# A change to a kernel

A Trainium2 kernel in Tile for eight cores. Each change is traced through the code before it is run; then its result is given, and at the end why.

## The inputs

From the reference program:

~~~python
kernel_name = 'mk_recurrent_d1_jaxref_r8_7c90e2'
~~~

The reference program's inputs, by name, type and shape, before any split over the cores:

~~~text
L0_attn_x: bfloat16 [4, 1024, 256]
L0_attn_q_w: bfloat16 [256, 256]
L0_attn_q_b: bfloat16 [256]
L0_attn_k_w: bfloat16 [256, 256]
L0_attn_k_b: bfloat16 [256]
L0_attn_v_w: bfloat16 [256, 256]
L0_attn_v_b: bfloat16 [256]
L0_attn_o_w: bfloat16 [256, 256]
L0_attn_o_b: bfloat16 [256]
L0_ffn_gate_w: bfloat16 [256, 8]
L0_ffn_fc1_w: bfloat16 [8, 256, 256]
L0_ffn_fc1_b: bfloat16 [8, 256]
L0_ffn_fc2_w: bfloat16 [8, 256, 256]
L0_ffn_fc2_b: bfloat16 [8, 256]
L0_ffn_alpha: bfloat16 [8]
~~~

## The kernel

This version passes the check below. Parts that the changes do not touch are left out, as marked.

~~~python
from contextlib import ExitStack
import concourse.bass as bass
from concourse import mybir
F32 = mybir.dt.float32
BF16 = mybir.dt.bfloat16
U32 = mybir.dt.uint32
ACTF = mybir.ActivationFunctionType
ALU = mybir.AluOpType
ENG = mybir.EngineType
AX = mybir.AxisListType
SHIFT = 25.0
HI = 75.0
LO = 68.0
EPS = 1e-5
def input_shard_spec():
    return {"L0_attn_x": (("core_a", "core_b"), None, None)}
def kernel(tc, ins, outs):
    nc = tc.nc
    out = outs[0]
    x = ins["L0_attn_x"]
    with ExitStack() as st:
        st.enter_context(nc.allow_low_precision(reason="bf16 operands, fp32 accumulation"))
        st.enter_context(nc.allow_non_contiguous_dma(reason="small bias loads"))
        sb = st.enter_context(tc.sbuf_pool(name="sb", bufs=1))
# ... lines 25 to 27 left out
        big = st.enter_context(tc.psum_pool(name="big", bufs=3))
        sm = st.enter_context(tc.psum_pool(name="sm", bufs=1))
        dram = st.enter_context(tc.tile_pool(name="dr", bufs=1, space=bass.MemoryType.DRAM))
# ... lines 31 to 33 left out
        xa = sb.tile([128, 8, 256], BF16, name="xa")
        wnat = {n: sb.tile([128, 2, 256], BF16, name=f"w{n}n") for n in "qkvo"}
        qraw = sb.tile([1, 4, 4, 16], BF16, name="qraw")
        kraw = sb.tile([1, 4, 4, 16], BF16, name="kraw")
        vcol = sb.tile([128, 2], BF16, name="vcol")
        obraw = sb.tile([1, 256], BF16, name="obraw")
        qA = sb.tile([128, 4, 4, 32], BF16, name="qA")
        kA = sb.tile([128, 4, 4, 32], BF16, name="kA")
        qR = sb.tile([128, 128], BF16, name="qR")
        kR = sb.tile([128, 128], BF16, name="kR")
        gwt = sb.tile([128, 2, 8], BF16, name="gwt")
        f1 = sb.tile([128, 8, 2, 256], BF16, name="f1")
        f2 = sb.tile([128, 8, 2, 256], BF16, name="f2")
        fb1 = sb.tile([128, 8, 2], BF16, name="fb1")
        alp = sb.tile([128, 8], BF16, name="alp")
# ... lines 49 to 61 left out
        epst = sb.tile([128, 1], F32, name="epst")
        nc.vector.memset(epst[:], EPS)
        dum = sb.tile([128, 1], F32, name="dum")
# ... lines 65 to 80 left out
        )
        def iota(ap, pat, base=0, cm=0):
            nc.gpsimd.iota(ap, pat, base=base, channel_multiplier=cm,
                           allow_small_or_imprecise_dtypes=True)
        pidx = sb.tile([128, 1], F32, name="pidx")
        idc = sb.tile([128, 128], F32, name="idc")
        jlo = sb.tile([128, 128], F32, name="jlo")
        irow = sb.tile([33, 128], F32, name="irow")
        thr = sb.tile([128, 1], F32, name="thr")
        par = sb.tile([128, 8], F32, name="par")
        hsrc = sb.tile([128, 2], F32, name="hsrc")
        wqT = sb.tile([128, 2, 16, 32], BF16, name="wqT")
        wkT = sb.tile([128, 2, 16, 32], BF16, name="wkT")
        VA = sb.tile([128, 8, 16, 32], BF16, name="VA")
        ones = sb.tile([128, 128], BF16, name="ones")
        cmb = sb.tile([128, 4, 32], BF16, name="cmb")
        cT = sb.tile([128, 4, 128], BF16, name="cT")
        fb2 = sb.tile([128, 256], BF16, name="fb2")
        obr = sb.tile([128, 256], BF16, name="obr")
        ident = sb.tile([128, 128], BF16, name="ident")
        hv = sb.tile([128, 1], F32, name="hv")
        perm = sb.tile([128, 128], BF16, name="perm")
        mA = sb.tile([128, 2, 128], BF16, name="mA")
        mB = sb.tile([128, 2, 64], BF16, name="mB")
        iota(pidx[:], [[0, 1]], cm=1)
        iota(idc[:], [[1, 128]])
        iota(jlo[:, 0:64], [[2, 64]])
# ... lines 108 to 111 left out
        warmt = sb.tile([128, 512], BF16, name="warmt")
# ... lines 113 to 131 left out
        for g in range(4):
            iota(thr[32 * g : 32 * g + 32, :], [[0, 1]], cm=4)
        iota(par[:], [[1, 8]])
        nc.gpsimd.memset(ones[:], 1.0)
        nc.gpsimd.memset(cmb[:], 0.0)
        nc.gpsimd.memset(cT[:], 0.0)
        nc.gpsimd.memset(fb2[:], 0.0)
        nc.gpsimd.memset(obr[:], 0.0)
        every = sb.tile([128, 4, 8, 256], BF16, name="every")
# ... lines 141 to 145 left out
        xo = sb.tile([128, 4, 256], BF16, name="xo")
# ... lines 147 to 175 left out
        def mask_consts():
            for b in range(2):
                thb = sb.tile([128, 1], F32, name=f"thb{b}")
                nc.vector.tensor_scalar(out=thb[:], in0=thr[:], scalar1=2.0 * b, scalar2=hv[:],
                                        op0=ALU.add, op1=ALU.add)
                nc.vector.tensor_scalar(out=mB[:, b, :], in0=jlo[:, 0:64], scalar1=thb[:],
                                        scalar2=None, op0=ALU.is_equal)
                nc.vector.tensor_scalar(out=mA[:, b, :], in0=jlo[:], scalar1=thb[:],
                                        scalar2=-1.0e30, op0=ALU.is_gt, op1=ALU.mult)
        sel = sb.tile([128, 2, 32], BF16, name="sel")
        inv = sb.tile([128, 4, 4, 2], F32, name="inv")
        lov = sb.tile([128, 4], F32, name="lov")
        mN = sb.tile([128, 2, 128], BF16, name="mN")
        mpad = sb.tile([128, 4, 4, 32], BF16, name="mpad")
        gm = sb.tile([128, 4, 4], F32, name="gm")
        mx0 = sb.tile([128, 2, 4, 4], F32, name="mx0")
        mx11 = sb.tile([128, 2, 4, 4], F32, name="mx11")
        gsqs = {}
        def guard_memsets():
            nc.gpsimd.memset(sel[:], 0.0)
            for g in range(4):
                nc.gpsimd.memset(sel[32 * g : 32 * g + 32, 0, g : g + 1], 1.0)
            nc.gpsimd.memset(inv[:], 0.0)
            for t in range(1, 4):
                for J in range(2 * t + 2):
                    if (t, J) != (1, 1):
                        lim = HI + SHIFT + max(0, 256 * t - 128 * J - 127)
                        nc.gpsimd.memset(inv[:, t, J // 2, J % 2 : J % 2 + 1], 1.0 / (lim * lim))
            nc.gpsimd.memset(lov[:, 0:1], 0.0)
            nc.gpsimd.memset(lov[:, 1:4], 1.0 / (LO - SHIFT))
            nc.gpsimd.memset(mpad[:], 0.0)
        def guard_consts():
            d1 = sb.tile([128, 2], F32, name="gd1")
            tok = sb.tile([128, 2], F32, name="tok")
            nc.vector.tensor_scalar(out=d1[:, 0:1], in0=thr[:], scalar1=4.0, scalar2=None,
                                    op0=ALU.is_ge)
            nc.vector.tensor_scalar(out=d1[:, 1:2], in0=thr[:], scalar1=64.0, scalar2=d1[:, 0:1],
                                    op0=ALU.is_le, op1=ALU.mult)
            nc.vector.tensor_scalar(out=sel[:, 0], in0=sel[:, 0], scalar1=d1[:, 1:2], scalar2=None,
                                    op0=ALU.mult)
            nc.vector.tensor_scalar(out=sel[:, 1], in0=sel[:, 0], scalar1=-1.0, scalar2=None,
                                    op0=ALU.mult)
            nc.vector.tensor_scalar(out=tok[:, 0:1], in0=pidx[:], scalar1=2.0, scalar2=hv[:],
                                    op0=ALU.mult, op1=ALU.add)
            nc.vector.tensor_scalar(out=tok[:, 1:2], in0=tok[:, 0:1], scalar1=-128.0, scalar2=None,
                                    op0=ALU.add)
            for b in range(2):
                nc.vector.tensor_scalar(out=mN[:, b, :], in0=jlo[:], scalar1=tok[:, b : b + 1],
                                        scalar2=-1.0e30, op0=ALU.is_gt, op1=ALU.mult)
        def guard_sq(t):
            gsq = gsqs[t] = sb.tile([128, 4, 512], BF16, name=f"gsq{t}")
            js = slice(2 * t, 2 * t + 2)
            q = QT[:, :, js, :].rearrange("p t j c -> p t (j c)")
            e = nc.gpsimd
            e.tensor_tensor(out=gsq[:, :, 0:256], in0=q, in1=q, op=ALU.mult)
            e.tensor_tensor(out=gsq[:, :, 256:384], in0=KT[t][:], in1=KT[t][:], op=ALU.mult)
            for j in range(2):
                e.tensor_tensor(
                    out=gsq[:, :, 384 + 64 * j : 448 + 64 * j], in0=QT[:, :, 2 * t + j, 0:64],
                    in1=KT[t][:, :, 64 * j : 64 * j + 64], op=ALU.mult)
        def guard_pe(t):
            gp = sm.tile([128, 4, 128], F32, name="oacc", tag="oacc")
            for s_, a, b in ((0, 0, 3), (1, 3, 4)):
                for T in range(4):
                    nc.tensor.matmul(
                        out=gp[32 * T : 32 * T + 32, a:b, :], lhsT=sel[:, s_, :],
                        rhs=gsqs[t][:, T, 128 * a : 128 * b], start=s_ == 0, stop=True,
                        tile_position=(0, 32 * T), skip_group_check=True)
            nc.vector.tensor_reduce(out=gm[:, t, :], in_=gp[:], axis=AX.X, op=ALU.max)
        def guard_flag():
            cs = sb.tile([128, 38], F32, name="cs")
            c4 = cs[:, 0:32].rearrange("p (t c j) -> p t c j", t=4, c=4)
            bc = [128, 4, 4, 2]
            nc.vector.tensor_tensor(
                out=c4, in0=gm[:, :, 2:3].unsqueeze(3).to_broadcast(bc),
                in1=gm[:, :, 0:2].unsqueeze(1).to_broadcast(bc), op=ALU.mult)
            nc.vector.tensor_tensor(out=c4, in0=c4, in1=inv[:], op=ALU.mult)
            nc.vector.tensor_tensor(out=cs[:, 32:36], in0=gm[:, :, 3], in1=lov[:], op=ALU.mult)
            nc.vector.tensor_reduce(out=cs[:, 36:37], in_=cs[:, 0:36], axis=AX.X, op=ALU.max)
            nc.vector.tensor_reduce(out=cs[:, 37:38], in_=mx11[:, 1], axis=AX.XY, op=ALU.max)
            nc.vector.tensor_scalar(out=cs[:, 37:38], in0=cs[:, 37:38], scalar1=HI + 128.0,
                                    scalar2=None, op0=ALU.is_gt)
            vio = sb.tile([128, 1], BF16, name="vio")
            nc.vector.tensor_scalar(out=vio[:], in0=cs[:, 36:37], scalar1=1.0,
                                    scalar2=cs[:, 37:38], op0=ALU.is_gt, op1=ALU.add)
            fp = sm.tile([1, 1], F32, name="oacc", tag="oacc")
            nc.tensor.matmul(out=fp[:], lhsT=vio[:], rhs=ones[:, 0:1], start=True, stop=True)
            f = sb.tile([1, 1], U32, name="flag")
            nc.vector.tensor_scalar(out=f[:], in0=fp[:], scalar1=1.0, scalar2=None, op0=ALU.min)
            return f
        def max_half(t, J, gp, mx):
            s_ = big.tile([128, 2, 512], F32, name="big", tag="big")
            for T in range(4):
                for g2 in range(2):
                    g = 2 * gp + g2
                    nc.tensor.matmul(
                        out=s_[:, g2, 128 * T : 128 * T + 128],
                        lhsT=KT[t][32 * g : 32 * g + 32, T, :],
                        rhs=QT[32 * g : 32 * g + 32, T, J, :], start=T == 0,
                        stop=T == 3 and J < 2 * t, tile_position=(32 * g, 0),
                        skip_group_check=True)
            if J >= 2 * t:
                for g2 in range(2):
                    nc.tensor.matmul(
                        out=s_[:, g2, :].rearrange("p (t c) -> p t c", t=4), lhsT=ident[:],
                        rhs=mN[:, J - 2 * t, :].unsqueeze(1).to_broadcast([128, 4, 128]),
                        start=False, stop=True, skip_group_check=True)
            nc.vector.tensor_reduce(
                out=mx[:, J, 2 * gp : 2 * gp + 2, :],
                in_=s_[:].rearrange("p g (t c) -> p g t c", t=4), axis=AX.X, op=ALU.max)
        def max_apply(t, mx, kp):
            m = mx[:, 0]
            if t:
                nc.vector.tensor_scalar(out=m, in0=m, scalar1=-256.0 * t, scalar2=None, op0=ALU.add)
            for J in range(1, 2 * t + 2):
                nc.vector.scalar_tensor_tensor(out=m, in0=mx[:, J], scalar=128.0 * J - 256.0 * t,
                                               in1=m, op0=ALU.add, op1=ALU.max)
            nc.vector.tensor_scalar(out=mpad[:, :, :, 18].rearrange("p t g -> p g t"), in0=m,
                                    scalar1=-1.0, scalar2=None, op0=ALU.mult)
            for T in range(4):
                nc.tensor.matmul(out=kp[:, T, :], lhsT=mpad[:, T].rearrange("p g d -> p (g d)"),
                                 rhs=ident[:], start=True, stop=True)
            nc.vector.tensor_tensor(out=KT[t][:], in0=KT[t][:], in1=kp, op=ALU.add)
        def true_max(t):
            nb = 2 * t + 2
            mx = sb.tile([128, nb, 4, 4], F32, name=f"mx{t}")
            for g in range(4):
                for T in range(4):
                    for J in range(0, nb, 4):
                        n = min(4, nb - J)
                        s_ = sm.tile([128, n, 128], F32, name="oacc", tag="oacc")
                        nc.tensor.matmul(
                            out=s_[:], lhsT=KT[t][32 * g : 32 * g + 32, T, :],
                            rhs=QT[32 * g : 32 * g + 32, T, J : J + n, :], start=True, stop=True,
                            tile_position=(32 * g, 0))
                        if J + n == nb:
                            nc.vector.tensor_tensor(out=s_[:, n - 2 : n, :], in0=s_[:, n - 2 : n, :],
                                                    in1=mN[:], op=ALU.add)
                        nc.vector.tensor_reduce(out=mx[:, J : J + n, g, T], in_=s_[:], axis=AX.X,
                                                op=ALU.max)
            kp = sm.tile([128, 4, 128], F32, name="oacc", tag="oacc")
            max_apply(t, mx, kp[:])
        def if_flag(f):
            rv = nc.values_load(f[0:1, 0:1], engines=[ENG.PE, ENG.DVE], min_val=0, max_val=1)
            with tc.If(rv == 1):
                for t in (1, 2, 3):
                    true_max(t)
        CQ = sb.tile([128, 4, 128], F32, name="CQ")
        CK = sb.tile([128, 4, 128], F32, name="CK")
        def cq_ck():
            for A, r, C, tag in ((qA, qR, CQ, "mm"), (kA, kR, CK, "oacc")):
                cp = sm.tile([128, 4, 128], F32, name=tag, tag=tag)
# ... lines 328 to 331 left out
        wvT = sb.tile([128, 2, 256], BF16, name="wvT")
        woT = sb.tile([128, 2, 256], BF16, name="woT")
        def wtrans(n):
            tag = "mm" if n in "qo" else "oacc"
            ps = sm.tile([128, 2, 256], BF16, name=tag, tag=tag)
            for oc in range(2):
                for kc in range(2):
                    nc.tensor.transpose(
                        out=ps[:, kc, oc * 128 : (oc + 1) * 128],
                        in_=wnat[n][:, oc, kc * 128 : (kc + 1) * 128],
                        identity=ident[:],
                    )
            return ps
        def wev(n, ps):
            if n in "qk":
                nc.scalar.activation(
                    out=(wqT if n == "q" else wkT)[:, :, :, 1:17],
                    in_=ps[:].rearrange("p c (h d) -> p c h d", d=16),
                    func=ACTF.Copy, scale=1.0 if n == "q" else 0.25,
                )
            else:
                nc.scalar.activation(out=(wvT if n == "v" else woT)[:], in_=ps[:], func=ACTF.Copy)
        def fold_bias():
            bp = sm.tile([1, 256], F32, name="mm", tag="mm")
            for kc in range(2):
                nc.tensor.matmul(out=bp[:], lhsT=vcol[:, kc : kc + 1], rhs=woT[:, kc, :],
                                 start=kc == 0, stop=kc == 1)
            nc.vector.tensor_tensor(out=obr[0:1, :], in0=bp[:], in1=obraw[:], op=ALU.add)
        xn = sb.tile([128, 8, 256], BF16, name="xn")
        xnT = sb.tile([128, 2, 8, 128], BF16, name="xnT")
        QT = sb.tile([128, 4, 8, 128], BF16, name="QT")
        KT = [sb.tile([128, 4, 128], BF16, name=f"KT{t}") for t in range(4)]
        lnb = {}
        mvs = sb.tile([128, 8, 2], F32, name="mvs")
        def ln_stats(t):
            st6 = lnp.tile([128, 2, 6], F32, name="st6")
            mv = mvs[:, 2 * t : 2 * t + 2, :]
            rs = lnp.tile([128, 2], F32, name="rs")
# ... lines 370 to 383 left out
        def trans(t):
            ps = big.tile([128, 2, 2, 128], F32, name="big", tag="big")
            for kc in range(2):
                for i in range(2):
                    nc.tensor.matmul(
                        out=ps[:, kc, i, :], lhsT=xn[:, 2 * t + i, kc * 128 : (kc + 1) * 128],
                        rhs=perm[:], start=True, stop=True,
                    )
            nc.scalar.activation(out=xnT[:, :, 2 * t : 2 * t + 2, :], in_=ps[:], func=ACTF.Copy)
        qps = {}
        kvs = {}
        def q_mm(t):
            qp = qps[t] = big.tile([128, 4, 256], F32, name="big", tag="big")
            for T in range(4):
                for kc in range(2):
                    nc.tensor.matmul(
                        out=qp[:, T, :], lhsT=wqT[:, kc, 4 * T : 4 * T + 4, :],
                        rhs=xnT[:, kc, 2 * t : 2 * t + 2, :], start=kc == 0, stop=kc == 1,
                    )
        def q_ev(t):
            nc.vector.tensor_tensor(
                out=QT[:, :, 2 * t : 2 * t + 2, :],
                in0=qps[t][:].rearrange("p t (j c) -> p t j c", j=2),
                in1=CQ[:].unsqueeze(2).to_broadcast([128, 4, 2, 128]), op=ALU.add)
        def kv_mm(t):
            kv = kvs[t] = big.tile([128, 2, 512], F32, name="big", tag="big")
            kp = kv[:, 0].rearrange("p (t c) -> p t c", t=4)
            for T in range(4):
                for kc in range(2):
                    nc.tensor.matmul(
                        out=kp[:, T, :], lhsT=wkT[:, kc, 4 * T : 4 * T + 4, :],
                        rhs=xnT[:, kc, 2 * t : 2 * t + 2, 0:64], start=kc == 0, stop=kc == 1,
                    )
            vp = kv[:, 1].rearrange("p (j c) -> p j c", j=2)
            for i in range(2):
                for kc in range(2):
                    nc.tensor.matmul(
                        out=vp[:, i, :], lhsT=xnT[:, kc, 2 * t + i, :], rhs=wvT[:, kc, :],
                        start=kc == 0, stop=kc == 1,
                    )
        def k_ev(t):
            nc.vector.tensor_tensor(
                out=KT[t][:], in0=kvs[t][:, 0].rearrange("p (t c) -> p t c", t=4),
                in1=CK[:], op=ALU.add)
        def v_ev(t):
            nc.scalar.activation(
                out=VA[:, 2 * t : 2 * t + 2, :, 1:17],
                in_=kvs[t][:, 1].rearrange("p (j h d) -> p j h d", j=2, d=16), func=ACTF.Copy)
        def warm(n):
            wp = big.tile([128, 2, 512], F32, name="big", tag="big")
            for i in range(n):
                nc.tensor.matmul(out=wp[:, 0, :], lhsT=warmt[:, 0:128], rhs=warmt[:],
                                 start=True, stop=True)
        xoT = sb.tile([128, 2, 512], BF16, name="xoT")
        G = sb.tile([128, 8, 512], BF16, name="G")
        fb1f = sb.tile([128, 8, 2], F32, name="fb1f")
        def router_pe():
            ps = big.tile([128, 2, 512], F32, name="big", tag="big")
            for kc in range(2):
                for J in range(8):
                    nc.tensor.matmul(
                        out=ps[:, kc, 64 * J : 64 * J + 64],
                        lhsT=xa[:, J, kc * 128 : (kc + 1) * 128], rhs=perm[:, 0:64],
                        start=True, stop=True)
            nc.scalar.activation(out=xoT[:], in_=ps[:], func=ACTF.Copy)
        def router_lg():
            lgp = sm.tile([128, 5, 8], F32, name="mm", tag="mm")
# ... lines 451 to 458 left out
        def gelu_table():
            nc.scalar.activation(out=dum[:], in_=epst[:], func=ACTF.Gelu)
        def fb1c():
            nc.vector.tensor_copy(out=fb1f[:], in_=fb1[:])
        def router_stats():
            mh = sb.tile([128, 2, 8, 2], BF16, name="mh")
            nc.vector.tensor_copy(out=mh[:, 0], in_=mvs[:])
            nc.vector.tensor_tensor(out=mh[:, 1], in0=mvs[:], in1=mh[:, 0], op=ALU.subtract)
            sp = sm.tile([128, 4, 2], F32, name="oacc", tag="oacc")
            mhv = mh[:].rearrange("p s (t b) f -> p s b t f", b=2)
            for s_ in range(2):
                for b in range(2):
                    nc.tensor.matmul(
                        out=sp[64 * b : 64 * b + 64], lhsT=perm[:, 0:64], rhs=mhv[:, s_, b],
                        start=s_ == 0, stop=s_ == 1, tile_position=(0, 64 * b),
                        skip_group_check=True)
            mv2 = sb.tile([128, 4, 2], F32, name="mv2")
            rs2 = sb.tile([128, 4], F32, name="rs2")
            nc.vector.tensor_copy(out=mv2[:], in_=sp[:])
            nc.scalar.activation(out=rs2[:], in_=mv2[:, :, 1], func=ACTF.Sqrt, bias=epst[:])
            return mv2, rs2
        def router_dve(lgp, rst):
            mv2, rs2 = rst
            gs = sb.tile([128, 8], F32, name="gs")
            nc.vector.tensor_copy(out=gs[:], in_=lgp[:, 4, :])
            lg = sb.tile([128, 4, 8], F32, name="lg")
            nmg = sb.tile([128, 4, 8], F32, name="nmg")
            bc = [128, 4, 8]
            nc.vector.reciprocal(out=rs2[:], in_=rs2[:])
            nc.vector.tensor_tensor(out=nmg[:], in0=gs[:].unsqueeze(1).to_broadcast(bc),
                                    in1=mv2[:, :, 0:1].to_broadcast(bc), op=ALU.mult)
            nc.vector.tensor_tensor(out=lg[:], in0=lgp[:, 0:4, :], in1=nmg[:], op=ALU.subtract)
            return lg, rs2, bc
        def router_dve1(r):
            lg, rs2, bc = r
            nc.vector.tensor_tensor(out=lg[:], in0=lg[:],
                                    in1=rs2[:].unsqueeze(2).to_broadcast(bc), op=ALU.mult)
            mx = sb.tile([128, 4, 8], F32, name="mx")
            mi = sb.tile([128, 4, 8], U32, name="mi")
            for t in range(4):
                nc.vector.max(out=mx[:, t, :], in_=lg[:, t, :])
            for t in range(4):
                nc.vector.max_index(out=mi[:, t, :], in_max=mx[:, t, :], in_values=lg[:, t, :])
            mif = sb.tile([128, 4, 2], F32, name="mif")
            nc.vector.tensor_copy(out=mif[:], in_=mi[:, :, 0:2])
            dl = sb.tile([128, 4], F32, name="dl")
            ex = sb.tile([128, 4], F32, name="ex")
            w12 = sb.tile([128, 4, 2], F32, name="w12")
            nc.vector.tensor_tensor(out=dl[:], in0=mx[:, :, 1], in1=mx[:, :, 0], op=ALU.subtract)
            oh = sb.tile([128, 4, 2, 8], F32, name="oh")
            bc4 = [128, 4, 2, 8]
            nc.vector.tensor_tensor(
                out=oh[:], in0=par[:].unsqueeze(1).unsqueeze(1).to_broadcast(bc4),
                in1=mif[:].unsqueeze(3).to_broadcast(bc4), op=ALU.is_equal)
            return lg, oh, dl, ex, w12, bc, bc4
        def router_exp(r):
            nc.scalar.activation(out=r[3][:], in_=r[2][:], func=ACTF.Tanh, scale=0.5)
        def router_dve2(r):
            lg, oh, dl, ex, w12, bc, bc4 = r
            for k in range(2):
                nc.vector.tensor_scalar(out=w12[:, :, k], in0=ex[:], scalar1=k - 0.5, scalar2=0.5,
                                        op0=ALU.mult, op1=ALU.add)
            nc.vector.tensor_tensor(out=oh[:], in0=oh[:],
                                    in1=w12[:].unsqueeze(3).to_broadcast(bc4), op=ALU.mult)
            nc.vector.tensor_tensor(out=lg[:], in0=oh[:, :, 0, :], in1=oh[:, :, 1, :], op=ALU.add)
            nc.vector.tensor_tensor(out=cmb[:, :, 0:8], in0=lg[:],
                                    in1=alp[:].unsqueeze(1).to_broadcast(bc), op=ALU.mult)
        def router_out():
            cps = sm.tile([32, 4, 128], BF16, name="mm", tag="mm")
            for t in range(4):
                nc.tensor.transpose(out=cps[:, t, :], in_=cmb[:, t, :], identity=ident[:])
            nc.vector.tensor_copy(out=cT[0:32], in_=cps[:])
            cd = dram.tile([8, 512], BF16, name="cd")
            nc.sync.dma_start(out=cd[:], in_=cT[0:8].rearrange("p t c -> p (t c)"))
            for e in range(0, 8, 4):
                nc.sync.dma_start(out=G[:, e : e + 4], in_=cd[e : e + 4, :].partition_broadcast(128))
        hT = sb.tile([128, 8, 2, 512], BF16, name="hT")
        def ffn1(e):
            hp = big.tile([128, 2, 512], F32, name="big", tag="big")
            for ic in range(2):
                for kc in range(2):
                    nc.tensor.matmul(
                        out=hp[:, ic, :], lhsT=f1[:, e, kc, ic * 128 : (ic + 1) * 128],
                        rhs=xnT[:, kc, :, 0:64], start=kc == 0, stop=kc == 1,
                    )
            for ic in range(2):
                nc.scalar.activation(out=hT[:, e, ic, :], in_=hp[:, ic, :], func=ACTF.Gelu,
                                     bias=fb1f[:, e, ic : ic + 1])
        def hmul(e):
            (nc.gpsimd if e >= 6 else nc.vector).tensor_tensor(
                out=hT[:, e], in0=hT[:, e], in1=G[:, e].unsqueeze(1).to_broadcast([128, 2, 512]),
                op=ALU.mult)
        gt = sb.tile([128, 4, 256], F32, name="gt")
        def ffn2(a):
            box = {}
            def first(i):
                if i == 0:
                    box["fp"] = sm.tile([128, 2, 256], F32, name="mm", tag="mm")
                nc.tensor.matmul(out=box["fp"][:, i, :], lhsT=cT[:, 2 * a + i, :], rhs=fb2[:],
                                 start=i == 0, stop=False, skip_group_check=True)
            def mid(i, e, ic):
                c = 128 * (2 * a + i)
                nc.tensor.matmul(
                    out=box["fp"][:, i, :], lhsT=hT[:, e, ic, c : c + 128], rhs=f2[:, e, ic, :],
                    start=False, stop=e == 7 and ic == 1, skip_group_check=True)
            def last():
                th = wk.tile([128, 2, 256], F32, name="th")
                nc.scalar.activation(out=th[:], in_=box["fp"][:], func=ACTF.Tanh, scale=0.5)
                nc.vector.scalar_tensor_tensor(out=gt[:, 2 * a : 2 * a + 2, :], in0=th[:],
                                               scalar=1.0, in1=box["fp"][:], op0=ALU.add,
                                               op1=ALU.mult)
            l = [lambda i=i: first(i) for i in range(2)]
            for e in range(8):
                for ic in range(2):
                    for i in range(2):
                        l.append(lambda i=i, e=e, ic=ic: mid(i, e, ic))
            l.append(last)
            return l
# ... lines 577 to 579 left out
        def qk_exp(t, J):
# ... lines 581 to 584 left out
            P = pb.tile([128, 4, 4, 128], BF16, name="P")
            Ps[t, J] = P
            for gp in range(2):
                s = big.tile([128, 2, 512], F32, name="big", tag="big")
# ... lines 589 to 598 left out
                if J >= 2 * t:
                    for b in range(2):
                        for g2 in range(2):
                            g = 2 * gp + g2
                            nc.tensor.matmul(
                                out=s[:, g2, 0 : 4 * w].rearrange(
                                    "p (t c) -> p t c", t=4)[:, :, 0:64],
                                lhsT=mA[32 * g : 32 * g + 32, b, :],
                                rhs=mB[32 * g : 32 * g + 32, b, :].unsqueeze(1).to_broadcast(
                                    [32, 4, 64]),
                                start=False, stop=b == 1,
                                tile_position=(32 * g, 0), skip_group_check=True,
                            )
# ... lines 612 to 615 left out
        def pv(t, J):
            if J == 0:
                oaccs[t] = sm.tile([128, 4, 128], F32, name="oacc", tag="oacc")
            P = Ps.pop((t, J))
            lo = 64 if J == 2 * t + 1 else 0
            for T in range(4):
                for g in range(4):
                    nc.tensor.matmul(
                        out=oaccs[t][32 * g : 32 * g + 32, T, lo:128],
                        lhsT=VA[:, J, 4 * T + g, :], rhs=P[:, g, T, lo:128],
                        start=J == 0 and T == 0, stop=J == 2 * t + 1,
                        tile_position=(0, 32 * g), skip_group_check=True)
        def ev_o(t):
            os_ = wk.tile([128, 4, 128], BF16, name="os")
            nc.vector.tensor_copy(out=os_[:], in_=oaccs[t][:])
            return os_
        def norm(os_, tag):
            tp = sm.tile([128, 4, 4, 32], BF16, name=tag, tag=tag)
# ... lines 634 to 636 left out
            rc = wk.tile([128, 4, 4, 1], F32, name="rc")
            nc.vector.reciprocal(out=rc[:], in_=tp[:, :, :, 0:1])
            at = wk.tile([128, 16, 16], BF16, name="at")
# ... lines 640 to 643 left out
        def trans_o(t, at, tag):
            aps = sm.tile([128, 2, 128], BF16, name=tag, tag=tag)
# ... lines 646 to 649 left out
            aTs[t] = sb.tile([128, 2, 128], BF16, name=f"aT{t}")
            nc.vector.tensor_copy(out=aTs[t][:], in_=aps[:])
        def final(t, n, k):
            sp = sm.tile([128, n, 256], F32, name="mm", tag="mm")
            for i in range(n):
                nc.tensor.matmul(out=sp[:, i, :], lhsT=ones[:], rhs=obr[:], start=i == 0,
                                 stop=False, skip_group_check=True)
                for kc in range(2):
                    nc.tensor.matmul(out=sp[:, i, :], lhsT=aTs[t + i][:, kc, :], rhs=woT[:, kc, :],
                                     start=False, stop=kc == 1, skip_group_check=True)
            ts = slice(t, t + n)
            v = wk.tile([128, n, 256], F32, name="v")
            nc.vector.scalar_tensor_tensor(out=v[:], in0=gt[:, ts, :], scalar=0.5, in1=sp[:],
                                           op0=ALU.mult, op1=ALU.mult)
            ot = sb.tile([128, n, 256], BF16, name=f"ot{t}")
            nc.vector.tensor_tensor(out=ot[:], in0=v[:], in1=xo[:, ts, :], op=ALU.add)
            ev = every[:, ts] if n == 1 else every[:, ts].rearrange("p t r d -> p r t d")
            src = ot[:, 0, :] if n == 1 else ot[:]
            inc = 0
            for i in range(n):
                inc += cc.remote_dma_broadcast_einops(
                    every[:, t + i], ot[:, i, :], remote_sem=cc.sems[k],
                    repeat="R p f -> S p R f")
            cc.wait_inc(cc.sems[k], inc, acquire=[every[:, ts]])
            orr = out[:, :, :].rearrange("b (t p h) d -> t p b (h d)", t=4, p=128, h=2)
            for i in range(n):
                nc.sync.dma_start(
                    out=orr[t + i], in_=every[:, t + i].rearrange("p (b h) d -> p b (h d)", h=2))
# ... lines 678 to 713 left out
        guard_sq(1)
        router_pe()
        rst = router_stats()
        trans(3)
        v_ev(1)
# ... lines 719 to 725 left out
        router_exp(rr)
        kv_mm(2)
        k_ev(2)
        v_ev(2)
        guard_sq(2)
        router_dve2(rr)
        ffn1(1)
        router_out()
        q_mm(3)
        q_ev(3)
        guard_consts()
        ffn1(2)
        kv_mm(3)
        k_ev(3)
        v_ev(3)
        guard_sq(3)
        max_half(1, 1, 0, mx11)
        ffn1(3)
        guard_pe(0)
        max_half(1, 1, 1, mx11)
        po = wtrans("o")
        wev("o", po)
        ffn1(4)
        guard_pe(1)
        fold_bias()
        ffn1(5)
        guard_pe(2)
        ffn1(6)
        hmul(6)
        guard_pe(3)
        ffn1(7)
        fA = guard_flag()
        hmul(7)
        for e in range(2):
            hmul(e)
        fa, fb = ffn2(1), ffn2(0)
        def fill(l, n):
            for _ in range(min(n, len(l))):
                l.pop(0)()
        fill(fa, 8)
        if_flag(fA)
        for e in range(2, 6):
            hmul(e)
        units = [(t, J) for t in (2, 3, 1, 0) for J in range(2 * t + 2)]
        pieces = [(0, J, gp, mx0) for J in range(2) for gp in range(2)]
        nfill = {0: 5, 1: 7, 2: 7, 3: 7, 4: 9, 6: 8, 7: 9, 8: 9, 9: 9}
        pend = []
        done = {}
        todo = []
        for k, (t, J) in enumerate(units):
            qk_exp(t, J)
            pend.append((t, J))
            fill(fa if k < 5 else fb, nfill.get(k, 0))
            if k >= 11 and todo:
# ... lines 780 to 786 left out
                    def n_(tt=tt):
                        done[tt] = norm(done[tt], "mm")
# ... lines 789 to 793 left out
            if 10 <= k < 14:
                max_half(*pieces.pop(0))
            if k == 15:
                kp = big.tile([128, 4, 128], F32, name="big", tag="big")
# ... lines 798 to 802 left out
        at = norm(os_, "oacc")
# ... lines 804 to 806 left out
~~~

## The check

Each version is built for the chip and then run in the instruction-level simulator with its race detector on. The run must end, and the outputs must be finite and agree with the reference within bounds. A version can fail by a data race, a semaphore race, a deadlock, NaN or inf, wrong values, a read of memory that it has not written, or a refusal by the build. The simulator fills memory that was never written with NaN and refuses most reads of bytes that still belong to an earlier tile. Tile gives a tile its slot at its first write; tiles of one tag take their slots in the order in which the code first writes them, while other ready work may be reordered; a deadlock over slots is found when the kernel is built.

## Change 1, to the kernel above

~~~diff
--- before.py
+++ after.py
@@ -100,8 +100,9 @@
         ident = sb.tile([128, 128], BF16, name="ident")
         hv = sb.tile([128, 1], F32, name="hv")
         perm = sb.tile([128, 128], BF16, name="perm")
-        mA = sb.tile([128, 2, 128], BF16, name="mA")
-        mB = sb.tile([128, 2, 64], BF16, name="mB")
+        mA = sb.tile([128, 128], BF16, name="mA")
+        eye = sb.tile([128, 2, 128], BF16, name="eye")
+        r64 = sb.tile([128, 2], F32, name="r64")
         iota(pidx[:], [[0, 1]], cm=1)
         iota(idc[:], [[1, 128]])
         iota(jlo[:, 0:64], [[2, 64]])
@@ -131,6 +132,8 @@
         nc.gpsimd.memset(VA[:, :, :, 17:32], 0.0)
         for g in range(4):
             iota(thr[32 * g : 32 * g + 32, :], [[0, 1]], cm=4)
+        for g in range(2):
+            iota(r64[64 * g : 64 * g + 64, :], [[64, 2]], cm=1)
         iota(par[:], [[1, 8]])
         nc.gpsimd.memset(ones[:], 1.0)
         nc.gpsimd.memset(cmb[:], 0.0)
@@ -175,38 +178,37 @@
                                     scalar2=None, op0=ALU.mult)
         def mask_consts():
             for b in range(2):
-                thb = sb.tile([128, 1], F32, name=f"thb{b}")
-                nc.vector.tensor_scalar(out=thb[:], in0=thr[:], scalar1=2.0 * b, scalar2=hv[:],
-                                        op0=ALU.add, op1=ALU.add)
-                nc.vector.tensor_scalar(out=mB[:, b, :], in0=jlo[:, 0:64], scalar1=thb[:],
+                nc.vector.tensor_scalar(out=eye[:, b, :], in0=idc[:], scalar1=r64[:, b : b + 1],
                                         scalar2=None, op0=ALU.is_equal)
-                nc.vector.tensor_scalar(out=mA[:, b, :], in0=jlo[:], scalar1=thb[:],
-                                        scalar2=-1.0e30, op0=ALU.is_gt, op1=ALU.mult)
+            th2 = sb.tile([128, 1], F32, name="th2")
+            nc.vector.tensor_scalar(out=th2[:], in0=r64[:, 0:1], scalar1=2.0, scalar2=hv[:],
+                                    op0=ALU.mult, op1=ALU.add)
+            nc.vector.tensor_scalar(out=mA[:], in0=jlo[:], scalar1=th2[:], scalar2=-1.0e30,
+                                    op0=ALU.is_gt, op1=ALU.mult)
         sel = sb.tile([128, 2, 32], BF16, name="sel")
-        inv = sb.tile([128, 4, 4, 2], F32, name="inv")
-        lov = sb.tile([128, 4], F32, name="lov")
+        inv = sb.tile([128, 4, 2, 8], F32, name="inv")
+        lov = sb.tile([128, 4, 2], F32, name="lov")
         mN = sb.tile([128, 2, 128], BF16, name="mN")
         mpad = sb.tile([128, 4, 4, 32], BF16, name="mpad")
-        gm = sb.tile([128, 4, 4], F32, name="gm")
+        gm = sb.tile([128, 4, 8], F32, name="gm")
         mx0 = sb.tile([128, 2, 4, 4], F32, name="mx0")
-        mx11 = sb.tile([128, 2, 4, 4], F32, name="mx11")
+        mx11 = sb.tile([128, 2], F32, name="mx11")
         gsqs = {}
         def guard_memsets():
             nc.gpsimd.memset(sel[:], 0.0)
             for g in range(4):
                 nc.gpsimd.memset(sel[32 * g : 32 * g + 32, 0, g : g + 1], 1.0)
             nc.gpsimd.memset(inv[:], 0.0)
-            for t in range(1, 4):
-                for J in range(2 * t + 2):
-                    if (t, J) != (1, 1):
-                        lim = HI + SHIFT + max(0, 256 * t - 128 * J - 127)
-                        nc.gpsimd.memset(inv[:, t, J // 2, J % 2 : J % 2 + 1], 1.0 / (lim * lim))
-            nc.gpsimd.memset(lov[:, 0:1], 0.0)
+            for i in range(2, 8):
+                for J in range(i + 1):
+                    if (i, J) != (2, 1):
+                        lim = HI + SHIFT + max(0, 128 * (i - J) - 127)
+                        nc.gpsimd.memset(inv[:, i // 2, i % 2, J : J + 1], 1.0 / (lim * lim))
+            nc.gpsimd.memset(lov[:, 0], 0.0)
             nc.gpsimd.memset(lov[:, 1:4], 1.0 / (LO - SHIFT))
             nc.gpsimd.memset(mpad[:], 0.0)
         def guard_consts():
             d1 = sb.tile([128, 2], F32, name="gd1")
-            tok = sb.tile([128, 2], F32, name="tok")
             nc.vector.tensor_scalar(out=d1[:, 0:1], in0=thr[:], scalar1=4.0, scalar2=None,
                                     op0=ALU.is_ge)
             nc.vector.tensor_scalar(out=d1[:, 1:2], in0=thr[:], scalar1=64.0, scalar2=d1[:, 0:1],
@@ -215,49 +217,49 @@
                                     op0=ALU.mult)
             nc.vector.tensor_scalar(out=sel[:, 1], in0=sel[:, 0], scalar1=-1.0, scalar2=None,
                                     op0=ALU.mult)
-            nc.vector.tensor_scalar(out=tok[:, 0:1], in0=pidx[:], scalar1=2.0, scalar2=hv[:],
-                                    op0=ALU.mult, op1=ALU.add)
-            nc.vector.tensor_scalar(out=tok[:, 1:2], in0=tok[:, 0:1], scalar1=-128.0, scalar2=None,
-                                    op0=ALU.add)
-            for b in range(2):
-                nc.vector.tensor_scalar(out=mN[:, b, :], in0=jlo[:], scalar1=tok[:, b : b + 1],
-                                        scalar2=-1.0e30, op0=ALU.is_gt, op1=ALU.mult)
         def guard_sq(t):
             gsq = gsqs[t] = sb.tile([128, 4, 512], BF16, name=f"gsq{t}")
             js = slice(2 * t, 2 * t + 2)
             q = QT[:, :, js, :].rearrange("p t j c -> p t (j c)")
-            e = nc.gpsimd
-            e.tensor_tensor(out=gsq[:, :, 0:256], in0=q, in1=q, op=ALU.mult)
+            nc.gpsimd.tensor_tensor(out=gsq[:, :, 0:256], in0=q, in1=q, op=ALU.mult)
+            e = nc.vector if t == 3 else nc.gpsimd
             e.tensor_tensor(out=gsq[:, :, 256:384], in0=KT[t][:], in1=KT[t][:], op=ALU.mult)
             for j in range(2):
                 e.tensor_tensor(
                     out=gsq[:, :, 384 + 64 * j : 448 + 64 * j], in0=QT[:, :, 2 * t + j, 0:64],
                     in1=KT[t][:, :, 64 * j : 64 * j + 64], op=ALU.mult)
         def guard_pe(t):
-            gp = sm.tile([128, 4, 128], F32, name="oacc", tag="oacc")
+            tag = "mm" if t % 2 else "oacc"
+            gp = sm.tile([128, 4, 128], F32, name=tag, tag=tag)
             for s_, a, b in ((0, 0, 3), (1, 3, 4)):
                 for T in range(4):
                     nc.tensor.matmul(
                         out=gp[32 * T : 32 * T + 32, a:b, :], lhsT=sel[:, s_, :],
                         rhs=gsqs[t][:, T, 128 * a : 128 * b], start=s_ == 0, stop=True,
                         tile_position=(0, 32 * T), skip_group_check=True)
-            nc.vector.tensor_reduce(out=gm[:, t, :], in_=gp[:], axis=AX.X, op=ALU.max)
+            nc.vector.tensor_reduce(out=gm[:, t, :], in_=gp[:].rearrange("p a (b c) -> p (a b) c", b=2), axis=AX.X,
+                                    op=ALU.max)
         def guard_flag():
-            cs = sb.tile([128, 38], F32, name="cs")
-            c4 = cs[:, 0:32].rearrange("p (t c j) -> p t c j", t=4, c=4)
-            bc = [128, 4, 4, 2]
+            cs = sb.tile([128, 74], F32, name="cs")
+            q2 = sb.tile([128, 4, 2], F32, name="q2")
+            c4 = cs[:, 0:64].rearrange("p (t b j) -> p t b j", t=4, b=2)
+            bc = [128, 4, 2, 8]
+            nc.vector.tensor_reduce(out=q2[:], in_=gm[:, :, 0:4].rearrange("p t (j b) -> p t j b", b=2),
+                                    axis=AX.X, op=ALU.max)
+            nc.vector.tensor_tensor(out=cs[:, 64:72].rearrange("p (t b) -> p t b", b=2),
+                                    in0=gm[:, :, 6:8], in1=lov[:], op=ALU.mult)
             nc.vector.tensor_tensor(
-                out=c4, in0=gm[:, :, 2:3].unsqueeze(3).to_broadcast(bc),
-                in1=gm[:, :, 0:2].unsqueeze(1).to_broadcast(bc), op=ALU.mult)
+                out=c4, in0=gm[:, :, 4:6].unsqueeze(3).to_broadcast(bc),
+                in1=q2[:].rearrange("p t j -> p (t j)").unsqueeze(1).unsqueeze(1).to_broadcast(bc),
+                op=ALU.mult)
+            nc.vector.tensor_tensor(out=cs[:, 73:74], in0=mx11[:, 0:1], in1=mx11[:, 1:2], op=ALU.max)
             nc.vector.tensor_tensor(out=c4, in0=c4, in1=inv[:], op=ALU.mult)
-            nc.vector.tensor_tensor(out=cs[:, 32:36], in0=gm[:, :, 3], in1=lov[:], op=ALU.mult)
-            nc.vector.tensor_reduce(out=cs[:, 36:37], in_=cs[:, 0:36], axis=AX.X, op=ALU.max)
-            nc.vector.tensor_reduce(out=cs[:, 37:38], in_=mx11[:, 1], axis=AX.XY, op=ALU.max)
-            nc.vector.tensor_scalar(out=cs[:, 37:38], in0=cs[:, 37:38], scalar1=HI + 128.0,
+            nc.vector.tensor_scalar(out=cs[:, 73:74], in0=cs[:, 73:74], scalar1=HI + 128.0,
                                     scalar2=None, op0=ALU.is_gt)
+            nc.vector.tensor_reduce(out=cs[:, 72:73], in_=cs[:, 0:72], axis=AX.X, op=ALU.max)
             vio = sb.tile([128, 1], BF16, name="vio")
-            nc.vector.tensor_scalar(out=vio[:], in0=cs[:, 36:37], scalar1=1.0,
-                                    scalar2=cs[:, 37:38], op0=ALU.is_gt, op1=ALU.add)
+            nc.vector.tensor_scalar(out=vio[:], in0=cs[:, 72:73], scalar1=1.0,
+                                    scalar2=cs[:, 73:74], op0=ALU.is_gt, op1=ALU.add)
             fp = sm.tile([1, 1], F32, name="oacc", tag="oacc")
             nc.tensor.matmul(out=fp[:], lhsT=vio[:], rhs=ones[:, 0:1], start=True, stop=True)
             f = sb.tile([1, 1], U32, name="flag")
@@ -276,20 +278,36 @@
                         skip_group_check=True)
             if J >= 2 * t:
                 for g2 in range(2):
-                    nc.tensor.matmul(
-                        out=s_[:, g2, :].rearrange("p (t c) -> p t c", t=4), lhsT=ident[:],
-                        rhs=mN[:, J - 2 * t, :].unsqueeze(1).to_broadcast([128, 4, 128]),
-                        start=False, stop=True, skip_group_check=True)
+                    r = slice(64 * g2, 64 * g2 + 64)
+                    nc.tensor.matmul(
+                        out=s_[:, g2, :].rearrange("p (t c) -> p t c", t=4),
+                        lhsT=eye[r, J - 2 * t, :],
+                        rhs=mA[r, :].unsqueeze(1).to_broadcast([64, 4, 128]),
+                        start=False, stop=True, tile_position=(64 * g2, 0), skip_group_check=True)
             nc.vector.tensor_reduce(
                 out=mx[:, J, 2 * gp : 2 * gp + 2, :],
                 in_=s_[:].rearrange("p g (t c) -> p g t c", t=4), axis=AX.X, op=ALU.max)
+        def pair_max(gp):
+            s_ = big.tile([128, 2, 512], F32, name="big", tag="big")
+            for T in range(4):
+                for g2 in range(2):
+                    g = 2 * gp + g2
+                    nc.tensor.matmul(
+                        out=s_[:, g2, 64 * T : 64 * T + 64],
+                        lhsT=QT[32 * g : 32 * g + 32, T, 1, :],
+                        rhs=KT[1][32 * g : 32 * g + 32, T, 0:64], start=T == 0, stop=T == 3,
+                        tile_position=(32 * g, 0), skip_group_check=True)
+            nc.vector.tensor_reduce(out=mx11[:, gp : gp + 1], in_=s_[:, :, 0:256], axis=AX.XY,
+                                    op=ALU.max)
         def max_apply(t, mx, kp):
             m = mx[:, 0]
             if t:
                 nc.vector.tensor_scalar(out=m, in0=m, scalar1=-256.0 * t, scalar2=None, op0=ALU.add)
             for J in range(1, 2 * t + 2):
-                nc.vector.scalar_tensor_tensor(out=m, in0=mx[:, J], scalar=128.0 * J - 256.0 * t,
-                                               in1=m, op0=ALU.add, op1=ALU.max)
+                r = slice(64 if J == 2 * t + 1 else 0, 128)
+                nc.vector.scalar_tensor_tensor(
+                    out=mx[r, 0], in0=mx[r, J], scalar=128.0 * J - 256.0 * t, in1=mx[r, 0],
+                    op0=ALU.add, op1=ALU.max)
             nc.vector.tensor_scalar(out=mpad[:, :, :, 18].rearrange("p t g -> p g t"), in0=m,
                                     scalar1=-1.0, scalar2=None, op0=ALU.mult)
             for T in range(4):
@@ -318,6 +336,14 @@
         def if_flag(f):
             rv = nc.values_load(f[0:1, 0:1], engines=[ENG.PE, ENG.DVE], min_val=0, max_val=1)
             with tc.If(rv == 1):
+                tok = sb.tile([128, 2], F32, name="tok")
+                nc.vector.tensor_scalar(out=tok[:, 0:1], in0=pidx[:], scalar1=2.0, scalar2=hv[:],
+                                        op0=ALU.mult, op1=ALU.add)
+                nc.vector.tensor_scalar(out=tok[:, 1:2], in0=tok[:, 0:1], scalar1=-128.0, scalar2=None,
+                                        op0=ALU.add)
+                for b in range(2):
+                    nc.vector.tensor_scalar(out=mN[:, b, :], in0=jlo[:], scalar1=tok[:, b : b + 1],
+                                            scalar2=-1.0e30, op0=ALU.is_gt, op1=ALU.mult)
                 for t in (1, 2, 3):
                     true_max(t)
         CQ = sb.tile([128, 4, 128], F32, name="CQ")
@@ -406,15 +432,16 @@
                 in0=qps[t][:].rearrange("p t (j c) -> p t j c", j=2),
                 in1=CQ[:].unsqueeze(2).to_broadcast([128, 4, 2, 128]), op=ALU.add)
         def kv_mm(t):
-            kv = kvs[t] = big.tile([128, 2, 512], F32, name="big", tag="big")
-            kp = kv[:, 0].rearrange("p (t c) -> p t c", t=4)
+            kt = big.tile([128, 4, 128], F32, name="big", tag="big")
+            vt = sm.tile([128, 2, 256], F32, name="oacc", tag="oacc")
+            kvs[t] = (kt, vt)
+            kp, vp = kt[:], vt[:]
             for T in range(4):
                 for kc in range(2):
                     nc.tensor.matmul(
                         out=kp[:, T, :], lhsT=wkT[:, kc, 4 * T : 4 * T + 4, :],
                         rhs=xnT[:, kc, 2 * t : 2 * t + 2, 0:64], start=kc == 0, stop=kc == 1,
                     )
-            vp = kv[:, 1].rearrange("p (j c) -> p j c", j=2)
             for i in range(2):
                 for kc in range(2):
                     nc.tensor.matmul(
@@ -423,12 +450,12 @@
                     )
         def k_ev(t):
             nc.vector.tensor_tensor(
-                out=KT[t][:], in0=kvs[t][:, 0].rearrange("p (t c) -> p t c", t=4),
+                out=KT[t][:], in0=kvs[t][0][:],
                 in1=CK[:], op=ALU.add)
         def v_ev(t):
             nc.scalar.activation(
                 out=VA[:, 2 * t : 2 * t + 2, :, 1:17],
-                in_=kvs[t][:, 1].rearrange("p (j h d) -> p j h d", j=2, d=16), func=ACTF.Copy)
+                in_=kvs[t][1][:].rearrange("p j (h d) -> p j h d", d=16), func=ACTF.Copy)
         def warm(n):
             wp = big.tile([128, 2, 512], F32, name="big", tag="big")
             for i in range(n):
@@ -545,10 +572,11 @@
                 nc.scalar.activation(out=hT[:, e, ic, :], in_=hp[:, ic, :], func=ACTF.Gelu,
                                      bias=fb1f[:, e, ic : ic + 1])
         def hmul(e):
-            (nc.gpsimd if e >= 6 else nc.vector).tensor_tensor(
+            (nc.gpsimd if e < 3 else nc.vector).tensor_tensor(
                 out=hT[:, e], in0=hT[:, e], in1=G[:, e].unsqueeze(1).to_broadcast([128, 2, 512]),
                 op=ALU.mult)
         gt = sb.tile([128, 4, 256], F32, name="gt")
+        HE = [3, 4, 5, 0, 6, 7, 1, 2]
         def ffn2(a):
             box = {}
             def first(i):
@@ -560,7 +588,7 @@
                 c = 128 * (2 * a + i)
                 nc.tensor.matmul(
                     out=box["fp"][:, i, :], lhsT=hT[:, e, ic, c : c + 128], rhs=f2[:, e, ic, :],
-                    start=False, stop=e == 7 and ic == 1, skip_group_check=True)
+                    start=False, stop=e == HE[-1] and ic == 1, skip_group_check=True)
             def last():
                 th = wk.tile([128, 2, 256], F32, name="th")
                 nc.scalar.activation(out=th[:], in_=box["fp"][:], func=ACTF.Tanh, scale=0.5)
@@ -568,7 +596,7 @@
                                                scalar=1.0, in1=box["fp"][:], op0=ALU.add,
                                                op1=ALU.mult)
             l = [lambda i=i: first(i) for i in range(2)]
-            for e in range(8):
+            for e in HE:
                 for ic in range(2):
                     for i in range(2):
                         l.append(lambda i=i, e=e, ic=ic: mid(i, e, ic))
@@ -597,18 +625,15 @@
                             tile_position=(32 * g, 0), skip_group_check=True,
                         )
                 if J >= 2 * t:
-                    for b in range(2):
-                        for g2 in range(2):
-                            g = 2 * gp + g2
-                            nc.tensor.matmul(
-                                out=s[:, g2, 0 : 4 * w].rearrange(
-                                    "p (t c) -> p t c", t=4)[:, :, 0:64],
-                                lhsT=mA[32 * g : 32 * g + 32, b, :],
-                                rhs=mB[32 * g : 32 * g + 32, b, :].unsqueeze(1).to_broadcast(
-                                    [32, 4, 64]),
-                                start=False, stop=b == 1,
-                                tile_position=(32 * g, 0), skip_group_check=True,
-                            )
+                    for g2 in range(2):
+                        r = slice(64 * g2, 64 * g2 + 64)
+                        nc.tensor.matmul(
+                            out=s[:, g2, 0 : 4 * w].rearrange(
+                                "p (t c) -> p t c", t=4)[:, :, 0:64],
+                            lhsT=mA[r, :],
+                            rhs=eye[r, 0, 0:64].unsqueeze(1).to_broadcast([64, 4, 64]),
+                            start=False, stop=True, tile_position=(64 * g2, 0),
+                            skip_group_check=True)
                 nc.scalar.activation(
                     out=P[:, 2 * gp : 2 * gp + 2, :, lo:128],
                     in_=s[:, :, 0 : 4 * w].rearrange("p g (t c) -> p g t c", t=4),
@@ -711,11 +736,12 @@
         fb1c()
         kv_mm(1)
         k_ev(1)
+        v_ev(1)
         guard_sq(1)
         router_pe()
         rst = router_stats()
+        guard_consts()
         trans(3)
-        v_ev(1)
         gelu_table()
         q_mm(2)
         lgp = router_lg()
@@ -723,60 +749,55 @@
         ffn1(0)
         rr = router_dve(lgp, rst)
         rr = router_dve1(rr)
+        kv_mm(2)
+        v_ev(2)
         router_exp(rr)
-        kv_mm(2)
         k_ev(2)
-        v_ev(2)
         guard_sq(2)
+        ffn1(1)
+        q_mm(3)
         router_dve2(rr)
-        ffn1(1)
+        q_ev(3)
         router_out()
-        q_mm(3)
-        q_ev(3)
-        guard_consts()
         ffn1(2)
         kv_mm(3)
         k_ev(3)
         v_ev(3)
         guard_sq(3)
-        max_half(1, 1, 0, mx11)
+        pair_max(0)
         ffn1(3)
         guard_pe(0)
-        max_half(1, 1, 1, mx11)
+        pair_max(1)
         po = wtrans("o")
         wev("o", po)
+        guard_pe(1)
         ffn1(4)
-        guard_pe(1)
-        fold_bias()
+        guard_pe(2)
         ffn1(5)
-        guard_pe(2)
+        guard_pe(3)
+        hmul(0)
         ffn1(6)
-        hmul(6)
-        guard_pe(3)
+        fA = guard_flag()
         ffn1(7)
-        fA = guard_flag()
-        hmul(7)
-        for e in range(2):
+        for e in range(1, 8):
             hmul(e)
         fa, fb = ffn2(1), ffn2(0)
         def fill(l, n):
             for _ in range(min(n, len(l))):
                 l.pop(0)()
-        fill(fa, 8)
         if_flag(fA)
-        for e in range(2, 6):
-            hmul(e)
+        fold_bias()
         units = [(t, J) for t in (2, 3, 1, 0) for J in range(2 * t + 2)]
         pieces = [(0, J, gp, mx0) for J in range(2) for gp in range(2)]
-        nfill = {0: 5, 1: 7, 2: 7, 3: 7, 4: 9, 6: 8, 7: 9, 8: 9, 9: 9}
+        nfill = {k: 6 for k in range(1, 13)}
         pend = []
         done = {}
         todo = []
         for k, (t, J) in enumerate(units):
             qk_exp(t, J)
             pend.append((t, J))
-            fill(fa if k < 5 else fb, nfill.get(k, 0))
-            if k >= 11 and todo:
+            fill(fa or fb, nfill.get(k, 0))
+            if k >= 13 and todo:
                 todo.pop(0)()
             while len(pend) > 1:
                 u = pend.pop(0)
@@ -791,9 +812,9 @@
                         todo.append(lambda: final(2, 2, 0))
                     if tt == 1:
                         todo.append(lambda: final(1, 1, 1))
-            if 10 <= k < 14:
+            if 12 <= k < 16:
                 max_half(*pieces.pop(0))
-            if k == 15:
+            if k == 16:
                 kp = big.tile([128, 4, 128], F32, name="big", tag="big")
                 max_apply(0, mx0, kp[:])
         pv(*pend.pop(0))
~~~

### Trace

1. Hunks in order.
 - `mA` shrinks to [128,128], `mB` goes, `eye` [128,2,128] and `r64` [128,2] arrive; `r64` is filled by two iotas.
 - `mask_consts` builds `eye`, `th2`, `mA`.
 - `inv`, `lov`, `gm` and `mx11` change shape; `tok` and `mN` move from `guard_consts` into the `tc.If`.
 - `guard_sq(3)` splits between gpsimd and vector. `guard_pe` alternates tags "mm"/"oacc" and reduces to 8 columns. `guard_flag` is re-indexed (`cs` 74 wide, new `q2`).
 - `max_half` masks with 64-row matmuls; `pair_max` is new; `max_apply` takes a partition slice.
 - `kv_mm` splits into `kt` (tag "big") and `vt` (tag "oacc").
 - `hmul` engines and the `HE` order change; the `qk_exp` mask uses 64-row matmuls; the schedule is reordered.

2. Are the mask constants right? `iota(r64[64 * g : 64 * g + 64, :], [[64, 2]], cm=1)` gives p%64 in column 0 and 64+p%64 in column 1, if the partition count restarts per slice. The old `thr` used slices of 32 with cm=4, and the old mask needed 4·(p%32) in each group, so it restarts. Thus eye[p,0,c]=1 at c=p%64, and eye[p,1,c]=1 at c=64+p%64. `th2`=2(p%64)+hv. All of `r64` is written on gpsimd before the vector reads, and Tile tracks that tile.

3. Does the `qk_exp` mask equal the old one? The new output at (m,c) is Σk mA[k,m]·eye[k,0,c] = mA[c,m], that is −1e30 where jlo[m] > 2c+hv. The old sum over b and 32 rows had thresholds 4i+2b+hv, covering 0,2,…,126 plus hv. `mB` matched jlo[c] to the threshold, so exactly one row fired. For c=0, 31 and 63 the thresholds are hv, 62+hv and 126+hv, the same in both provided jlo[0:64] is 2c+hv. The lines completing `jlo` are left out, but the old equality needed that value. Equal.

4. Is the `max_half` mask right? Row p gets mA[p−64J] only when p lies in 64J..64J+63. J=0, p≥64: the old threshold was at least 128+hv, so nothing was masked, and the new product is zero. J=1, p<64: the old threshold was negative and masked all; the new one masks nothing. Does that leak? `r = slice(64 if J == 2 * t + 1 else 0, 128)` keeps rows 0–63 of that J out of the maximum. For t=0, J=1 runs on rows 64–127 only. In `true_max`, J=3, 5, 7 skip rows that were wholly masked. Both SBUF inputs start at partition 64, one quadrant, so the two-input VectorE hazard does not arise. Closed.

5. Can the 64-row mask collide in PSUM with the 32-row score matmuls? For gp=0 the scores use rows 0 and 32; mask g2=0 needs rows 0–63, so it waits for both, and mask g2=1 follows in order. For gp=1 the scores use rows 64 (bank 0) and 96 (bank 1), and mask g2=0 uses rows 0–63 into bank 0, disjoint rows. The Trainium skill (PSUM) reports a collision for different row tiles "of one tiling mode" on one bank × quadrant; here the modes are 32 and 64 rows, and the skill does not say what a mode switch does. The TensorE page says matmuls start and complete in program order, so values accumulate in order, but overlap on silicon is not excluded. This stays an open risk.

6. Accumulation bits: each bank has start at T=0 on its first score matmul and the mask follows with start=False, so it adds on all 128 partitions. In `pair_max` T=0 clears bank g2 and T=1..3 overwrite fresh columns. Columns 0–255 are written, and `s_[:, :, 0:256]` reads exactly those. No unwritten read.

7. Is the `guard_flag` indexing consistent? `gp` has four groups of 128, and b=2 splits each into 64s: gm 0,1 are block 2t of Q, 2,3 block 2t+1, 4,5 the two K halves, 6,7 the diagonal products. `q2` takes pair maxima, flattened to J=2t+j. `inv[:, i // 2, i % 2, J]` has i=2t+b, matching `c4`. The omitted (2,1) pair is K columns 0:64 of t=1 against QT block 1, what `pair_max` measures; (3,1) gets limit 100+129=229. Columns 0–63 and 64–71 of `cs` are written before the reduce over 0:72, and 73 before its compare. `mx11` is filled by gp=0 and 1. `lov` rows 0 and 1:4 cover all four. Closed.

8. Who writes `mN` before a read? Its only remaining reader is `true_max`, inside the same `tc.If`, after the loop that writes it. `tok` is written there too, on DVE, which is among `engines=[ENG.PE, ENG.DVE]`. `max_half` no longer reads `mN`.

9. "oacc" order: does `vt` deadlock the single slot? `vt`(1) is read by `v_ev(1)`, moved ahead of `router_stats`, whose `sp` is next. `sp` is copied out before `vt`(2); `v_ev(2)` follows at once; `vt`(3) and `v_ev(3)` precede `guard_pe(0)`. Then come guard_pe(2), the flag `fp`, `true_max` and `oaccs`, each preceded by its reader. The t=0 calls are in lines left out; `v_ev(0)` depends only on `kv_mm(0)`, so it can be scheduled when ready. `vt` is 2·256·4=2048 bytes, one bank.

10. "mm" order: `lgp`, `cps`, `po`, guard_pe(1), guard_pe(3), `bp`, then fa's and fb's `fp`. All earlier ones are evacuated before the next: `wev` reads `po`, reduces read the guards, `fold_bias` reads `bp` before unit 1. Each of fa and fb has 2+32+1=35 entries. k=1..5 takes 30, k=6 takes the last 5, k=7..11 takes 30 of fb, k=12 the last 5. At k=13 `todo` may use "mm", with both accumulations finished.

11. "big" order: 3 slots. kt(2), hp(1), qp(3), hp(2), kt(3) each have their reader (k_ev, gelu, q_ev) issued shortly after, with no reader waiting on a later tile. The 3·2+2 banks total 8.

12. Loop end: the units number 6+8+4+2=20. Pieces run at k=12..15, `max_apply` at 16, and t=0 scores begin at k=18, after KT[0] is updated. `todo` empties t=2 at 13 and 14 if it holds two items; the t=3 items are appended at k=14 and run from 15. `gt` is complete by k=12, before any `final`.

13. `HE` is a permutation of 0..7 with stop at e=2, its last. `hmul` covers 0 (early) and 1..7, each once. GpSimd takes 0–2, SBUF only. `guard_sq(3)` on vector has SBUF inputs from partition 0. `fold_bias` writes `obr` before `final` reads it.

14. `guard_consts` moved earlier: it needs `sel` from `guard_memsets`, whose call is not in the reordered part and so lies in the left-out lines before it; `thr` is written above. Order holds.

15. Weighing: no value, slot or unwritten read fails. The riskiest new access is the gp=1 mask into a bank another row tile just wrote; program order of matmuls closes its values, while bank overlap stays a possibility and not a certainty. The forecast is a pass.

Verdict before the run: it passes the check (chance of passing: 73 in 100).

### Result

The version passed the check.

## Why change 1 passed

A near version deadlocked:

~~~text
concourse.bass_interp.DeadlockException: Deadlock detected!
Tile oacc_495 (needed by I-496, InstMatmult from kernel.py::498) is waiting for a slot of tag 'oacc' (without tag= or offset=, a tile's tag is its name) of pool 'sm' (bufs=1); all of that tag's slots are held by oacc_455.
If the tiles on a line above must be live at the same time, raise bufs= for their tag or give some of them another tag.
Core 0, ins I-497, InstMatmult from kernel.py::498 deadlocked waiting for instruction I-496, InstMatmult from kernel.py::498 to start in instruction I-497
[cut]
~~~

From that version to this one:

~~~diff
--- before.py
+++ after.py
@@ -737,4 +737,5 @@
         kv_mm(1)
         k_ev(1)
+        v_ev(1)
         guard_sq(1)
         router_pe()
@@ -742,5 +743,4 @@
         guard_consts()
         trans(3)
-        v_ev(1)
         gelu_table()
         q_mm(2)
~~~

The change moves the V half of `kv_mm` from a two-bank `big` tile to `vt`, of tag "oacc" in pool `sm`, which has `bufs=1`. The code's declaration, the message and the text of the check together give the rule: one slot, handed on only after the previous tile's readers, with tiles first written in code order.

`router_stats` also takes an "oacc" tile, `sp`. In the passing version `v_ev(1)` stands right after `k_ev(1)`, so the only reader of `vt` for t=1 is issued before `router_stats()` asks for the slot. `sp` is then copied out by `nc.vector.tensor_copy(out=mv2[:], in_=sp[:])` before `kv_mm(2)`.

In the near version `v_ev(1)` comes after `router_stats()` and `trans(3)`. `sp` waits for a slot that `vt` holds. Likely the ring closes on the scalar engine: `router_stats` issues a Sqrt activation that needs `mv2`, hence `sp`, and `v_ev(1)`, also on scalar, is queued behind it. The message says a matmul's tile oacc_495 waits while oacc_455 holds the slot. Its line 498 is, by the printed line counts and the hunk offset of 27, the matmul of `router_stats`. No other "oacc" tile is made between `kv_mm(1)` and that call, so the holder is `vt`.

The unchanged kernel had the late `v_ev(1)` safely because V then lay in the `big` tile, outside "oacc". The deadlock arises while building, so nothing reaches a chip.

The trace in hindsight. The forecast was right. Step 9 decided it: it noted `v_ev(1)`, "moved ahead of `router_stats`, whose `sp` is next", which is the placement the near version lacks. Step 10 holds: `fold_bias` reads `bp` before unit 1, and its counts of the fills are right. Step 9 leaned on left-out lines for t=0 with "can be scheduled when ready"; the pass settles that for the build. As a reason it does not hold in this kernel: in the near version `v_ev(1)` also depends only on `kv_mm(1)`, and the build deadlocked, so here the place of the reader in the code is what must be checked. Step 3 leaned on the left-out end of `jlo`, step 14 on the unseen call of `guard_memsets`, and step 12 on the left-out `todo` lines. Step 5's doubt about row tiles sharing a bank on silicon stays open: not run on a chip.

To carry over. When a tile is moved to a tag with one slot and `tc.manual_schedule` makes the engines keep the written order, check that its last reader is issued before the next tile of that tag is first written, and that no instruction needing that next tile precedes the reader on the reader's own engine.
